# A change to a kernel

A Trainium2 kernel in raw Bass. Each change is traced through the code before it is run; then its result is given, and at the end why.

## The inputs

From the reference program:

~~~python
kernel_name = 'mk_flamingo_gated_d1_seqx_r8_2be15c'
~~~

The reference program's inputs, by name, type and shape:

~~~text
x: float32 [8, 128, 128]
ctx_1024: float32 [8, 128, 128]
g_xattn: float32 [1]
g_ffn: float32 [1]
L0_xattn_Wq: float32 [128, 128]
L0_xattn_bq: float32 [128]
L0_xattn_Wkv: float32 [128, 256]
L0_xattn_bkv: float32 [256]
L0_xattn_Wout: float32 [128, 128]
L0_xattn_bout: float32 [128]
L0_ffn_Wg: float32 [8, 128]
L0_ffn_W1: float32 [8, 512, 128]
L0_ffn_b1: float32 [8, 512]
L0_ffn_Wo: float32 [128, 256]
L0_ffn_bo: float32 [128]
~~~

## The kernel

This version passes the check below. Parts that the changes do not touch are left out, as marked.

~~~python
import concourse.bass as bass
from concourse import mybir
from contextlib import ExitStack
def flamingo_gated_block(nc, x, cT, pack1, wqkv, pack2, w1t, w1s, out):
    fp32, fp32r, u32 = mybir.dt.float32, mybir.dt.float32r, mybir.dt.uint32
    ALU, ACT, AX = mybir.AluOpType, mybir.ActivationFunctionType, mybir.AxisListType
    P, T, D = x.shape
    NH = 16
    HD = D // NH
    NG = 4
    HG = NH // NG
    GP = P // NG
# ... lines 13 to 15 left out
    LN_EPS, TOP_EPS = 1e-5, 1e-9
    T0 = 2
    RB = 4
    NP = T // 2
# ... lines 20 to 22 left out
    with es:
        def sb(name, shape, dt=fp32):
            return es.enter_context(nc.sbuf_tensor(name, shape, dt))
        def sem(name):
            return es.enter_context(nc.semaphore(name))
        xs = sb("xs", [P, T, D])
# ... lines 29 to 31 left out
        wproj = sb("wproj", [D, 3 * D])
        w1 = sb("w1", [D, NE, H2])
        w1l = sb("w1l", [D, NE, H2])
        ident = pk1[:, 0:128]
        head_mask = pk1[:, 128:132]
        row_mask = pk1[:, 132:136]
        bqc, bkc, bvc = pk1[:, 136:137], pk1[:, 137:138], pk1[:, 138:139]
        gates = pk1[:, 139:141]
        wout = pk2[:, 0:128]
        wo_in = pk2[:, 128:384]
        boutb = pk2[:, 384:512]
        bob = pk2[:, 512:640]
        wg_in = pk2[:, 640:648]
        wg_last = pk2[:, 648:656]
        iota8 = pk2[:, 656:664]
        ones_r = sb("ones_r", [P, P], fp32r)
        idle = sb("idle", [P, 512], mybir.dt.bfloat16)
        half_pow = sb("half_pow", [P, T])
        tanh_g = sb("tanh_g", [P, 2])
        wqs = sb("wqs", [D, D])
        bqs = sb("bqs", [D, 1])
        bvl = sb("bvl", [D, P])
        wout_t = sb("wout_t", [D, D])
        woT = sb("woT", [P, 2, D])
        wgT = sb("wgT", [D, NE])
        bob_t = sb("bob_t", [P, D])
        bout_t = sb("bout_t", [P, D])
        stats = sb("stats", [P, T, 6])
# ... lines 60 to 65 stand in the diff
        qk_lo = sb("qk_lo", [D, 2, 2, 2 * P], fp32r)
        q_hi_m = sb("q_hi_m", [D, 2, HG, P], fp32r)
# ... lines 68 to 77 left out
        x1 = sb("x1", [P, T, D])
        stats2 = sb("stats2", [P, 2, 6])
# ... lines 80 to 85 stand in the diff
        x_lo = sb("x_lo", [D, T, P], fp32r)
        lg = sb("lg", [P, T, NE])
# ... lines 88 to 103 left out
        w_hi = sb("w_hi", [D, NE, H2], fp32r)
# ... lines 105 to 113 left out
        ps = es.enter_context(nc.psum_tensor("ps", [P, 8, 512], fp32))
        MXB, SCB, PVB, QKB, AB, VEB = 0, 2, 4, 5, 6, 7
# ... lines 116 to 118 left out
        out_stored = [sem(f"out_stored{n}") for n in range(2)]
        pack1_loaded = sem("pack1_loaded")
# ... lines 121 to 127 stand in the diff
        pe_scores = sem("pe_scores")
        pe_values = sem("pe_values")
# ... lines 130 to 133 left out
        pe_xn2_turned = sem("pe_xn2_turned")
        pe_logits = sem("pe_logits")
        pe_hidden = sem("pe_hidden")
# ... lines 137 to 143 stand in the diff
        act_values = sem("act_values")
        act_attended = sem("act_attended")
        act_xn2 = sem("act_xn2")
        act_logits = sem("act_logits")
        act_router_exp = sem("act_router_exp")
        act_w1_high = sem("act_w1_high")
# ... lines 150 to 153 left out
        dve_v_zeroed = sem("dve_v_zeroed")
        dve_variances = sem("dve_variances")
# ... lines 156 to 162 stand in the diff
        dve_qk_low = sem("dve_qk_low")
        dve_maxima = sem("dve_maxima")
        dve_max_masked = sem("dve_max_masked")
# ... lines 166 to 172 stand in the diff
        dve_part_sums = sem("dve_part_sums")
        dve_gated_sums = sem("dve_gated_sums")
        dve_result = sem("dve_result")
        pool_constants = sem("pool_constants")
        pool_v_ones = sem("pool_v_ones")
# ... lines 178 to 184 stand in the diff
        pool_bias_residual = sem("pool_bias_residual")
        pool_residual = sem("pool_residual")
        block = es.enter_context(nc.Block())
        def bc(ap, n):
            return ap.unsqueeze(2).to_broadcast([ap.shape[0], ap.shape[1], n])
        def rep(ap, n):
# ... lines 191 to 196 stand in the diff
            flat = v_pad[:, :, :].rearrange("p b c -> p (b c)")
# ... lines 198 to 204 stand in the diff
        ROUTE = {EARLY: (2,), EARLY + 1: (3,), EARLY + 2: (4, 5), EARLY + 3: (6,), EARLY + 4: (7,), EARLY + 5: (8,),
                 EARLY + 6: (9, 10), EARLY + 7: (11,)}
        ROUTE_STAGES = 12
        steps = range(-3, T + 3)
        @block.sync
# ... lines 210 to 216 stand in the diff
                sp.dma_start(w1[:, 2 * n:2 * n + 2, :], w1t[:, 2 * n:2 * n + 2, :]).then_inc(w1_loaded[n], 16)
                sp.dma_start(w1l[:, 2 * n:2 * n + 2, :], w1s[:, 2 * n:2 * n + 2, :]).then_inc(w1_loaded[n], 16)
            for t in range(T):
                sp.wait_ge(dve_result, t + 1)
                sp.dma_start(out[t], y[:, t % 2, :]).then_inc(out_stored[t % 2], 16)
            for n in range(2):
                sp.wait_ge(out_stored[n], 16 * (T // 2))
        @block.gpsimd
        def _(pool):
            nc.gpsimd.memset(half_pow[:, :], -0.5).then_inc(pool_constants, 1)
            nc.gpsimd.memset(neg_max[:, :, :], 0.0).then_inc(pool_constants, 1)
            nc.gpsimd.memset(xn2[:, :, D - 1:D], 1.0).then_inc(pool_constants, 1)
            pool.wait_ge(pool_constants, 1)
            def inverse_deviation(n):
# ... lines 231 to 240 stand in the diff
                    pool.wait_ge(pack1_loaded, 16)
                pool.wait_ge(act_qk_high, 2 * p + 1)
                if t >= 2:
                    pool.wait_ge(pe_max_scores, 2 * (t - 1))
                nc.gpsimd.tensor_tensor(k_hi_m[:, t % 2], rep(qk_hi[:, p % 2, 1, c:c + P].bitcast(fp32), HG),
                                        bc(head_mask, P), ALU.mult).then_inc(pool_k_masked, 1)
            def queries_masked(t):
# ... lines 248 to 250 left out
                pool.wait_ge(act_qk_high, 2 * p + 2)
                nc.gpsimd.tensor_tensor(q_hi_m[:, t % 2], rep(qk_hi[:, p % 2, 0, c:c + P].bitcast(fp32), HG),
                                        bc(head_mask, P), ALU.mult).then_inc(pool_q_masked, 1)
                pool.wait_ge(dve_qk_low, 2 * p + 1)
                nc.gpsimd.tensor_tensor(q_lo_m[:, t % 2], rep(qk_lo[:, p % 2, 0, c:c + P].bitcast(fp32), HG),
                                        bc(head_mask, P), ALU.mult).then_inc(pool_q_masked, 1)
            def w1_centred(e):
                pool.wait_ge(w1_loaded[e // 2], 32)
                nc.gpsimd.tensor_tensor(w1[:, e, :], w1[:, e, :], w1l[:, e, :],
                                        ALU.subtract).then_inc(pool_w1_centred, 1)
            def w1_low(e):
                pool.wait_ge(act_w1_high, e + 1)
                nc.gpsimd.tensor_tensor(w_lo[:, e, :], w1[:, e, :], w_hi[:, e, :].bitcast(fp32),
                                        ALU.subtract).then_inc(pool_w1_low, 1)
            def expert_added(t, e):
# ... lines 266 to 268 left out
                nc.gpsimd.tensor_tensor(gacc[:, t % 2, :], gacc[:, t % 2, :], gl[:, e - 1, :],
                                        ALU.add).then_inc(pool_experts_added, 1)
# ... lines 271 to 276 stand in the diff
                                        ALU.mult).then_inc(pool_bias_residual, 1)
                pool.wait_ge(pool_bias_residual, 2 * b + 1)
                nc.gpsimd.tensor_tensor(x1[:, t:t + RB, :], x1[:, t:t + RB, :], bo_share[:, :, :],
                                        ALU.add).then_inc(pool_bias_residual, 1)
# ... lines 281 to 302 stand in the diff
                        expert_added(0, e)
            for t in range(T):
                if t == RB:
                    bias_residual(1)
                for e in range(4 if t == 0 else 1, NE - 2 if t < T - 1 else LAST_ADDED + 1):
# ... lines 308 to 313 stand in the diff
                act.wait_ge(pe_scores, 2 * t + half + 1)
                if t >= 2:
                    act.wait_ge(pe_values, 2 * (t - 2) + half + 1)
                nc.scalar.activation(probs[:, t % 2, 2 * half:2 * half + 2, :], ps[:, SCB:SCB + 2, :],
                                     ACT.Exp).then_inc(act_probs, 1)
            def logits_out(t):
                act.wait_ge(pe_logits, t + 1)
                nc.scalar.copy(lg[:, t, :], ps[:, AB, 0:NE]).then_inc(act_logits, 1)
            def router_exp(b):
                act.wait_ge(dve_routed, ROUTE_STAGES * b + 2)
# ... lines 324 to 338 stand in the diff
                    act.wait_ge(dve_v_zeroed, 1)
                if p >= 2:
                    act.wait_ge(pe_values, 4 * (p - 1))
                nc.scalar.copy(v_heads(4 * (p % 2), 4)[:, :, :, 0:HD],
                               ps[:, AB, 0:2 * P].rearrange("p (b k c) -> p b k c", b=4,
                                                            c=HD)).then_inc(act_v, 1)
            def sigmoid(n):
                if n >= 3:
                    act.wait_ge(dve_gated, 2 * (n - 2))
                for k, e in enumerate(((0, 2),) if n < LAST else ((0, 1), (1, 2))):
                    act.wait_ge(pe_hidden, n + 1 + k)
                    b = 2 * (n % 3)
                    nc.scalar.activation(sig[:, n % 3, e[0]:e[1], :], ps[:, b + e[0]:b + e[1], HH:H2],
                                         ACT.Sigmoid).then_inc(act_sigmoids, 1)
            def hidden_out(t):
# ... lines 354 to 356 left out
                nc.scalar.copy(gT[:, t % 2, :, :], ps[:, 6, 0:2 * P]).then_inc(act_gated, 1)
# ... lines 358 to 397 stand in the diff
                    if t >= 2:
                        act.wait_ge(pe_attention_out, t - 1)
                    nc.scalar.copy(attT[:, t % 2, :], ps[:, AB, 0:P]).then_inc(act_attended, 1)
                if on(i - 2):
                    t = i - 2
# ... lines 403 to 409 stand in the diff
                    sigmoid(0)
                if i == T:
                    sigmoid(3)
                if i == T + 1:
                    sigmoid(5)
                if i == T + 2:
                    sigmoid(6)
            for n in range(EARLY, T * PAIRS):
                sigmoid(n)
# ... lines 419 to 424 left out
        def _(dve):
# ... lines 426 to 430 left out
            def statistics(n):
                tiles = range(GROUPS[n], GROUPS[n + 1])
                dve.wait_ge(x_loaded[n > 0], 16)
                for t in tiles:
                    last = nc.vector.bn_stats(stats[:, t, :], xs[:, t, :])
                link(last)
                for t in tiles:
                    last = nc.vector.bn_aggr(mv[:, t, :], stats[:, t, :])
                link(last)
# ... lines 440 to 449 stand in the diff
                dve.wait_ge(act_qk_high, 2 * (p + 1))
# ... lines 451 to 457 stand in the diff
                dve.wait_ge(pe_max_scores, 2 * t + half + 1)
                if half == 0 and t >= 2:
                    dve.wait_ge(pe_maxima_turned, t - 1)
                if half == 0 and t == 0:
                    dve.wait_ge(pool_constants, 3)
                nm = neg_max[:, t % 2, :].rearrange("p (g c) -> p g c", g=NG)
                nc.vector.tensor_reduce(nm[:, 2 * half:2 * half + 2, 0:HG],
                                        ps[:, MXB:MXB + 2, :].rearrange("p g (r j) -> p g r j", r=HG),
                                        AX.X, ALU.max, negate=True).then_inc(dve_maxima, 1)
            def route(b, stages):
                t0 = RB * b
                L = lg[:, t0:t0 + RB, :]
                for k in stages:
                    if k > 0:
                        dve.wait_ge(dve_routed, ROUTE_STAGES * b + k)
                    if k == 0:
                        dve.wait_ge(act_logits, t0 + RB)
                        last = nc.vector.tensor_reduce(lmax[:, :], L, AX.X, ALU.max)
                    elif k == 1:
                        last = nc.vector.tensor_tensor(lsub[:, :, :], L, bc(lmax[:, :], NE), ALU.subtract)
                    elif k == 2:
                        dve.wait_ge(act_router_exp, b + 1)
                        if b:
                            link(nc.vector.tensor_scalar(lsub[:, :, :], pe8[:, :, :], -1.0, 1.0, ALU.mult, ALU.add))
                            link(nc.vector.reciprocal(lsub[:, :, :], lsub[:, :, :]))
                            link(nc.vector.tensor_tensor(pe8[:, :, :], pe8[:, :, :], lsub[:, :, :], ALU.mult))
                        last = nc.vector.tensor_reduce(psum8[:, :], pe8[:, :, :], AX.X, ALU.add)
                    elif k == 3:
                        last = nc.vector.reciprocal(prec8[:, :], psum8[:, :])
                    elif k == 4:
                        last = nc.vector.tensor_tensor(pr8[:, :, :], pe8[:, :, :], bc(prec8[:, :], NE), ALU.mult)
                    elif k == 5:
                        for n in range(RB):
                            last = nc.vector.max(top8[:, n, :], pr8[:, n, :])
                    elif k == 6:
                        for n in range(RB):
                            nc.vector.max_index(idx8[:, n, :], top8[:, n, :], pr8[:, n, :])
                        last = nc.vector.tensor_tensor(s2[:, :], top8[:, :, 0], top8[:, :, 1], ALU.add)
                    elif k == 7:
                        nc.vector.tensor_copy(idxf[:, :, :], idx8[:, :, 0:2])
                        last = nc.vector.tensor_scalar(s2[:, :], s2[:, :], TOP_EPS, None, ALU.add)
                    elif k == 8:
                        for n in range(2):
                            nc.vector.tensor_tensor(eq8[:, n, :, :], rep(iota8, RB), bc(idxf[:, :, n], NE),
                                                    ALU.is_equal)
                        last = nc.vector.reciprocal(r2[:, :], s2[:, :])
                    elif k == 9:
                        last = nc.vector.tensor_tensor(w2[:, :, :], top8[:, :, 0:2], bc(r2[:, :], 2), ALU.mult)
                    elif k == 10:
                        nc.vector.tensor_tensor(scomb[:, t0:t0 + RB], w2[:, :, 0], w2[:, :, 1], ALU.add)
                        for n in range(2):
                            last = nc.vector.tensor_tensor(eq8[:, n, :, :], eq8[:, n, :, :], bc(w2[:, :, n], NE),
                                                           ALU.mult)
                    else:
                        last = nc.vector.tensor_tensor(comb[:, t0:t0 + RB, :], eq8[:, 0, :, :], eq8[:, 1, :, :],
                                                       ALU.add)
                    last.then_inc(dve_routed, 1)
            def gated(n):
# ... lines 516 to 518 left out
                for e in (2 * (n % PAIRS), 2 * (n % PAIRS) + 1):
# ... lines 520 to 531 left out
                    nc.vector.scalar_tensor_tensor(dst, ps[:, 2 * (n % 3) + e % 2, 0:HH], comb[:, t, e:e + 1],
                                                   sig[:, n % 3, e % 2, :], ALU.mult,
                                                   ALU.mult).then_inc(dve_gated, 1)
                    if n == LAST and e == NE - 2:
                        dve.wait_ge(pool_experts_added, (NE - 3) * t + LAST_ADDED)
                        dve.wait_ge(dve_part_sums, T)
                        nc.vector.tensor_tensor(gb[:, :], gb[:, :], gacc[:, t % 2, :],
                                                ALU.add).then_inc(dve_part_sums, 1)
                if n == LAST - 1 or (n < LAST and n % PAIRS == PAIRS - 1):
                    dve.wait_ge(dve_gated, 2 * (n + 1))
                    nc.vector.tensor_tensor(gb[:, :], gl[:, e - 2, :], gl[:, e - 1, :],
                                            ALU.add).then_inc(dve_part_sums, 1)
            def experts_sum(t):
                if t >= 2:
                    dve.wait_ge(pe_gated_turned, t - 1)
                if t < T - 1:
                    dve.wait_ge(dve_part_sums, t + 1)
                    dve.wait_ge(pool_experts_added, (NE - 3) * (t + 1))
                    nc.vector.tensor_tensor(gsum[:, t % 2, :], gb[:, :], gacc[:, t % 2, :],
                                            ALU.add).then_inc(dve_gated_sums, 1)
                else:
                    dve.wait_ge(dve_part_sums, T + 1)
                    link(nc.vector.tensor_tensor(gb[:, :], gb[:, :], gl[:, NE - 3, :], ALU.add))
                    dve.wait_ge(dve_gated, NE * T)
                    nc.vector.tensor_tensor(gsum[:, t % 2, :], gb[:, :], gl[:, NE - 2, :],
                                            ALU.add).then_inc(dve_gated_sums, 1)
            def result(t):
# ... lines 559 to 563 left out
                nc.vector.tensor_tensor(y[:, t % 2, :], ps[:, 7, 0:D], x1[:, t, :], ALU.add).then_inc(dve_result, 1)
# ... lines 565 to 594 stand in the diff
                    if t == 0:
                        dve.wait_ge(pool_residual, 1)
                    nc.vector.tensor_tensor(x1[:, t, :], ps[:, VEB, 0:D], x1[:, t, :], ALU.add).then_inc(dve_x1, 1)
                    dve.wait_ge(dve_x1, t + 1)
                    link(nc.vector.bn_stats(stats2[:, t % 2, :], x1[:, t, :]))
# ... lines 600 to 607 stand in the diff
                    route(0, range(2, 8))
                if i == 0:
# ... lines 610 to 615 stand in the diff
                    o = ps[:, VEB, 0:2 * P].rearrange("p (k c) -> p k c", c=GP)[:, :, 0:2 * (HD + 1)].rearrange(
# ... lines 617 to 621 left out
                    nc.vector.tensor_tensor(att[:, t % 2, :].rearrange("p (k h c) -> p k h c", h=2, c=HD),
                                            o[:, :, :, 0:HD],
                                            rd.unsqueeze(3).to_broadcast([P, NH // 2, 2, HD]),
                                            ALU.mult).then_inc(dve_attended, 1)
                if on(i + 1):
# ... lines 627 to 630 left out
                    nc.vector.tensor_tensor(max_m[:, t % 2, :, :], rep(ps[:, VEB, 0:P], HG), bc(row_mask, P),
# ... lines 632 to 640 stand in the diff
                if i == T:
# ... lines 642 to 661 stand in the diff
                    gated(0)
# ... lines 663 to 671 left out
            for n in range(EARLY, T * PAIRS):
# ... lines 673 to 679 left out
                elif n % PAIRS == PAIRS - 1 and EARLY < n < LAST:
# ... lines 681 to 684 left out
        @block.tensor
# ... lines 686 to 705 stand in the diff
                last.then_inc(pe_v_projected, 1)
            def max_scores(t, half):
                n = 2 * t + half
                p, c = t // 2, P * (t % 2)
                if half == 0:
                    pe.wait_ge(act_qk_high, 2 * (p + 1))
                    pe.wait_ge(pool_k_masked, t + 1)
                if n >= 1:
                    pe.wait_ge(dve_maxima, n)
                for g in (2 * half, 2 * half + 1):
                    r = slice(GP * g, GP * (g + 1))
                    last = mm(ps[:, MXB + g % 2, :], qk_hi[r, p % 2, 0, c:c + P], k_hi_m[r, t % 2, :, :], start=True,
                              stop=True)
                last.then_inc(pe_max_scores, 1)
            def scores(t, half):
# ... lines 721 to 724 left out
                if half == 0:
                    pe.wait_ge(pool_q_masked, 2 * (t + 1))
                    pe.wait_ge(dve_qk_low, 2 * (p + 1))
                    if t == 0:
                        pe.wait_ge(dve_ones, 1)
                gs = [(ps[:, SCB + g % 2, :], slice(GP * g, GP * (g + 1))) for g in (2 * half, 2 * half + 1)]
                for o, r in gs:
                    mm(o, qk_hi[r, p % 2, 1, c:c + P], q_hi_m[r, t % 2, :, :], start=True, stop=False)
                for o, r in gs:
                    mm(o, qk_hi[r, p % 2, 1, c:c + P], q_lo_m[r, t % 2, :, :], start=False, stop=False)
                for o, r in gs:
                    mm(o, qk_lo[r, p % 2, 1, c:c + P], q_hi_m[r, t % 2, :, :], start=False, stop=False)
                if half == 0:
                    pe.wait_ge(dve_max_masked, t + 1)
                for o, r in gs:
                    last = mm(o, ones_r[r, :], max_m[r, t % 2, :, :], start=False, stop=True)
                last.then_inc(pe_scores, 1)
            def weighted(t, half):
                pe.wait_ge(act_probs, 2 * t + half + 1)
                if half == 0:
                    pe.wait_ge(act_v, t // 2 + 1)
# ... lines 746 to 749 left out
                for gp in range(2):
                    for r in range(HG):
                        last = mm(ps[GP * r:GP * (r + 1), PVB, P * gp:P * (gp + 1)], v_slot(t, half, HG * gp + r),
                                  probs[:, t % 2, 2 * half + gp, P * r:P * (r + 1)], start=(half == 0 and gp == 0),
# ... lines 754 to 762 stand in the diff
                if j == 0:
                    pe.wait_ge(dve_x_low, t + 1)
# ... lines 765 to 774 left out
                for e in (2 * j, 2 * j + 1):
                    o = ps[:, 2 * (n % 3) + e % 2, :]
                    mm(o, x_hi[:, t, :], w_hi[:, e, :], start=True, stop=False)
                    mm(o, x_hi[:, t, :], w_lo[:, e, :], start=False, stop=False)
                    last = mm(o, x_lo[:, t, :], w_hi[:, e, :], start=False, stop=True)
                    if n == LAST and e % 2 == 0:
                        last.then_inc(pe_hidden, 1)
# ... lines 782 to 787 stand in the diff
                    last = mm(ps[:, 7, 0:D], gT[:, t % 2, k, :], woT[:, k, :], start=(k == 0), stop=(k == 1))
                last.then_inc(pe_ffn_out, 1)
            def turn(t):
                pe.wait_ge(dve_gated_sums, t + 1)
                if t == 0:
                    pe.wait_ge(act_logits, T)
                else:
                    pe.wait_ge(act_gated, t)
# ... lines 796 to 817 stand in the diff
                    if on(i):
                        pe.wait_ge(dve_max_masked, i + 1)
                    mm(ps[:, VEB, 0:D], attT[:, t % 2, :], wout_t[:, :], start=True,
                       stop=True).then_inc(pe_attention_out, 1)
                if on(i - 1):
# ... lines 823 to 842 stand in the diff
                    t = i - 1
# ... lines 844 to 848 left out
                    for k in range(2):
                        last = nc.tensor.transpose(ps[:, VEB, P * k:P * (k + 1)],
                                                   o_sb[:, t % 2, P * k:P * (k + 1)], ident)
                    last.then_inc(pe_values_turned, 1)
                if on(i):
                    weighted(i, 0)
                if on(i + 1):
                    t = i + 1
                    pe.wait_ge(dve_maxima, 2 * (t + 1))
                    if t == 1:
                        pe.wait_ge(dve_bout_scaled, 1)
# ... lines 860 to 879 stand in the diff
                if i == T:
                    experts(3)
                if on(i - 2):
                    t = i - 2
                    if on(i - 1):
# ... lines 885 to 891 stand in the diff
                if i == T + 1:
# ... lines 893 to 903 left out
def kernel(**inputs):
# ... lines 905 to 909 left out
    T, P, D = x.shape
# ... lines 911 to 933 left out
    w1t = W1.transpose(2, 0, 1).copy()
    w1t[127] = b1
    w1s = np.broadcast_to(W1[:, :, 127][None], (D, NE, H2)).copy()
# ... lines 937 to 953 left out
~~~

## The check

Each version is built for the chip and then run in the instruction-level simulator with its race detector on. The run must end, and the outputs must be finite and agree with the reference within bounds. A version can fail by a data race, a semaphore race, a deadlock, NaN or inf, wrong values, a read of memory that it has not written, or a refusal by the build. The simulator fills memory that was never written with NaN and refuses most reads of bytes that still belong to an earlier tile.

## Change 1, to the kernel above

~~~diff
--- before.py
+++ after.py
@@ -60,6 +60,7 @@
         mv = sb("mv", [P, T, 2])
         var_eps = sb("var_eps", [P, T])
         rstd = sb("rstd", [P, T])
+        shift = sb("shift", [P, T])
         xn = sb("xn", [P, 4, D])
         xT = sb("xT", [D, 2, 2 * P])
         qk_hi = sb("qk_hi", [D, 2, 2, 2 * P], fp32r)
@@ -80,6 +81,7 @@
         mv2 = sb("mv2", [P, 2, 2])
         var2 = sb("var2", [P, 2])
         rstd2 = sb("rstd2", [P, 2])
+        shift2 = sb("shift2", [P, 2])
         xn2 = sb("xn2", [P, 2, D])
         xn2T = sb("xn2T", [D, 2, P])
         x_hi = sb("x_hi", [D, T, P], fp32r)
@@ -121,7 +123,8 @@
         pack2_loaded = sem("pack2_loaded")
         wqkv_loaded = sem("wqkv_loaded")
         pe_xn_turned = sem("pe_xn_turned")
-        pe_projected = sem("pe_projected")
+        pe_keys = sem("pe_keys")
+        pe_queries = sem("pe_queries")
         pe_v_projected = sem("pe_v_projected")
         pe_max_scores = sem("pe_max_scores")
         pe_maxima_turned = sem("pe_maxima_turned")
@@ -137,7 +140,11 @@
         pe_gated_turned = sem("pe_gated_turned")
         pe_ffn_out = sem("pe_ffn_out")
         act_tanh = sem("act_tanh")
+        act_xn = sem("act_xn")
         act_xT = sem("act_xT")
+        act_normed2 = sem("act_normed2")
+        act_out_weights = sem("act_out_weights")
+        act_ffn_weights = sem("act_ffn_weights")
         act_qk_high = sem("act_qk_high")
         act_v = sem("act_v")
         act_probs = sem("act_probs")
@@ -156,7 +163,7 @@
         dve_wq_scaled = sem("dve_wq_scaled")
         dve_bq_scaled = sem("dve_bq_scaled")
         dve_ones = sem("dve_ones")
-        dve_out_weights = sem("dve_out_weights")
+        dve_v_bias = sem("dve_v_bias")
         dve_bout_scaled = sem("dve_bout_scaled")
         dve_ffn_weights = sem("dve_ffn_weights")
         dve_xn = sem("dve_xn")
@@ -166,7 +173,6 @@
         dve_attended = sem("dve_attended")
         dve_x1 = sem("dve_x1")
         dve_variance2 = sem("dve_variance2")
-        dve_xn2 = sem("dve_xn2")
         dve_x_low = sem("dve_x_low")
         dve_routed = sem("dve_routed")
         dve_gated = sem("dve_gated")
@@ -178,7 +184,9 @@
         pool_rstd = sem("pool_rstd")
         pool_k_masked = sem("pool_k_masked")
         pool_q_masked = sem("pool_q_masked")
+        pool_shift = sem("pool_shift")
         pool_rstd2 = sem("pool_rstd2")
+        pool_shift2 = sem("pool_shift2")
         pool_w1_centred = sem("pool_w1_centred")
         pool_w1_low = sem("pool_w1_low")
         pool_experts_added = sem("pool_experts_added")
@@ -191,6 +199,10 @@
             return ap.unsqueeze(1).to_broadcast([ap.shape[0], n, ap.shape[1]])
         def on(t):
             return 0 <= t < T
+        def queries_bank(p):
+            return SCB + 1 if p == 0 else QKB
+        def xn_bank(p):
+            return PVB if p == 0 else QKB
         def v_heads(b, n):
             return v_pad[:, b:b + n, 0:256].rearrange("p b (k c) -> p b k c", c=GP)
         def v_slot(t, half, k):
@@ -198,7 +210,8 @@
             at = (t % 4) * 2 * VB + 256 * half + GP * k
             return flat[:, at:at + GP]
         GROUPS = (0, T0, 2 * T0, T)
-        FILL = (16, 4, 8, 4)
+        FILL = (12, 4, 8, 6)
+        REST = 3
         LAST = T * PAIRS - 1
         LAST_ADDED = 3
         EARLY = 7
@@ -210,7 +223,6 @@
         def _(sp):
             sp.dma_start(xs[:, 0:T0], x[:, 0:T0]).then_inc(x_loaded[0], 16)
             sp.dma_start(pk1[:, :], pack1).then_inc(pack1_loaded, 16)
-            sp.dma_start(wproj[:, :], wqkv).then_inc(wqkv_loaded, 16)
             sp.dma_start(xs[:, T0:T], x[:, T0:T]).then_inc(x_loaded[1], 16)
             sp.dma_start(pk2[:, :], pack2).then_inc(pack2_loaded, 16)
             for n in range(PAIRS):
@@ -231,10 +243,14 @@
                 g = slice(GROUPS[n], GROUPS[n + 1])
                 pool.wait_ge(dve_variances, n + 1)
                 nc.gpsimd.tensor_tensor(rstd[:, g], var_eps[:, g], half_pow[:, g], ALU.pow).then_inc(pool_rstd, 1)
+                if n:
+                    pool.wait_ge(pool_rstd, n + 1)
+                    nc.gpsimd.tensor_tensor(shift[:, g], mv[:, g, 0], rstd[:, g], ALU.mult).then_inc(pool_shift, 1)
+                    pool.wait_ge(pool_shift, 2 * n - 1)
+                    nc.gpsimd.tensor_scalar(shift[:, g], shift[:, g], -1.0, None, ALU.mult).then_inc(pool_shift, 1)
             inverse_deviation(0)
             pool.wait_ge(dve_v_zeroed, 1)
             nc.gpsimd.memset(v_heads(0, 8)[:, :, :, HD:HD + 1], 1.0).then_inc(pool_v_ones, 1)
-            inverse_deviation(1)
             def keys_masked(t):
                 p, c = t // 2, P * (t % 2)
                 if t == 0:
@@ -271,6 +287,8 @@
             def bias_residual(b):
                 t = RB * b
                 pool.wait_ge(dve_routed, ROUTE_STAGES * (b + 1))
+                if b == 0:
+                    pool.wait_ge(act_ffn_weights, 2)
                 if b:
                     pool.wait_ge(pool_bias_residual, 2 * b)
                 nc.gpsimd.tensor_tensor(bo_share[:, :, :], rep(bob_t[:, :], RB), bc(scomb[:, t:t + RB], D),
@@ -281,22 +299,29 @@
             for i in steps:
                 if on(i + 1):
                     queries_masked(i + 1)
-                if i == 0:
-                    pool.wait_ge(dve_bout_scaled, 1)
-                    nc.gpsimd.tensor_tensor(x1[:, :, :], xs[:, :, :], rep(bout_t[:, :], T),
-                                            ALU.add).then_inc(pool_residual, 1)
+                if on(i):
+                    w1_centred(i)
+                if on(i + 2):
+                    keys_masked(i + 2)
+                if i == -2:
+                    inverse_deviation(1)
+                if i == -1:
+                    inverse_deviation(2)
                 if on(i - 2):
                     t = i - 2
                     pool.wait_ge(dve_variance2, t + 1)
                     nc.gpsimd.tensor_tensor(rstd2[:, t % 2:t % 2 + 1], var2[:, t % 2:t % 2 + 1],
                                             half_pow[:, 0:1], ALU.pow).then_inc(pool_rstd2, 1)
-                if on(i + 2):
-                    keys_masked(i + 2)
-                if i == -2:
-                    inverse_deviation(2)
+                    pool.wait_ge(pool_rstd2, t + 1)
+                    nc.gpsimd.tensor_scalar(shift2[:, t % 2:t % 2 + 1], mv2[:, t % 2, 0:1],
+                                            rstd2[:, t % 2:t % 2 + 1], -1.0, ALU.mult,
+                                            ALU.mult).then_inc(pool_shift2, 1)
                 if on(i):
-                    w1_centred(i)
                     w1_low(i)
+                if i == 0:
+                    pool.wait_ge(dve_bout_scaled, 1)
+                    nc.gpsimd.tensor_tensor(x1[:, :, :], xs[:, :, :], rep(bout_t[:, :], T),
+                                            ALU.add).then_inc(pool_residual, 1)
                 if i == T:
                     bias_residual(0)
                     for e in range(1, 4):
@@ -308,6 +333,7 @@
                     expert_added(t, e)
         @block.scalar
         def _(act):
+            act.dma_start(wproj[:, :], wqkv).then_inc(wqkv_loaded, 16)
             act.dma_start(cts[:, 0:T0], cT[:, 0:T0]).then_inc(ctx_loaded[0], 16)
             act.dma_start(cts[:, T0:T], cT[:, T0:T]).then_inc(ctx_loaded[1], 16)
             def exp(t, half):
@@ -324,15 +350,27 @@
                 nc.scalar.activation(pe8[:, :, :], lsub[:, :, :],
                                      ACT.Sigmoid if b else ACT.Exp).then_inc(act_router_exp, 1)
             def high_parts(p):
-                act.wait_ge(pe_projected, p + 1)
                 if p == 0:
+                    act.wait_ge(pe_keys, 1)
                     act.wait_ge(pack1_loaded, 16)
-                    act.wait_ge(dve_bq_scaled, 1)
+                else:
+                    act.wait_ge(pe_queries, p + 1)
                 if p >= 2:
                     act.wait_ge(pe_scores, 4 * (p - 1))
-                for k in (1, 0):
-                    nc.scalar.activation(qk_hi[:, p % 2, k, :], ps[:, QKB, 2 * k * P:2 * (k + 1) * P], ACT.Identity,
-                                         bias=(bqs[:, :], bkc)[k]).then_inc(act_qk_high, 1)
+                nc.scalar.activation(qk_hi[:, p % 2, 1, :], ps[:, QKB, 2 * P:4 * P], ACT.Identity,
+                                     bias=bkc).then_inc(act_qk_high, 1)
+                if p == 0:
+                    act.wait_ge(pe_queries, 1)
+                    act.wait_ge(dve_bq_scaled, 1)
+                nc.scalar.activation(qk_hi[:, p % 2, 0, :], ps[:, queries_bank(p), 0:2 * P], ACT.Identity,
+                                     bias=bqs[:, :]).then_inc(act_qk_high, 1)
+            def normalized(t):
+                if t in GROUPS:
+                    act.wait_ge(pool_shift, 2 * GROUPS.index(t))
+                if t >= 4:
+                    act.wait_ge(pe_xn_turned, t // 2 - 1)
+                nc.scalar.activation(xn[:, t % 4, :], xs[:, t, :], ACT.Identity, bias=shift[:, t:t + 1],
+                                     scale=rstd[:, t:t + 1]).then_inc(act_xn, 1)
             def values_in(p):
                 act.wait_ge(pe_v_projected, p + 1)
                 if p == 0:
@@ -358,40 +396,62 @@
             for i in steps:
                 if on(i):
                     exp(i, 0)
+                if i % 2 == 0 and on(i + 2):
+                    high_parts((i + 2) // 2)
+                    values_in((i + 2) // 2)
+                if i % 2 == 1 and on(i + 3):
+                    p = (i + 3) // 2
+                    act.wait_ge(pe_xn_turned, p + 1)
+                    if p >= 2:
+                        act.wait_ge(pe_queries, p - 1)
+                    nc.scalar.copy(xT[:, p % 2, :], ps[:, xn_bank(p), 0:2 * P]).then_inc(act_xT, 1)
                 if on(i - 1):
                     t = i - 1
                     act.wait_ge(pe_values, 2 * (t + 1))
                     if t >= 2:
                         act.wait_ge(pe_values_turned, t - 1)
                     nc.scalar.copy(o_sb[:, t % 2, :], ps[:, PVB, 0:2 * P]).then_inc(act_values, 1)
+                if i == T:
+                    sigmoid(1)
                 if on(i - 3):
                     logits_out(i - 3)
-                if i == T:
-                    sigmoid(1)
-                if i % 2 == 0 and on(i + 2):
-                    high_parts((i + 2) // 2)
-                    values_in((i + 2) // 2)
                 if i == -2:
+                    normalized(2)
+                    normalized(3)
                     nc.scalar.activation(tanh_g[:, :], gates, ACT.Tanh).then_inc(act_tanh, 1)
+                if i == -1:
+                    act.wait_ge(pack2_loaded, 16)
+                    act.wait_ge(act_tanh, 1)
+                    nc.scalar.activation(wout_t[:, :], wout, ACT.Copy,
+                                         scale=tanh_g[:, 0:1]).then_inc(act_out_weights, 1)
+                    nc.scalar.activation(woT[:, :, :].rearrange("p k d -> p (k d)"), wo_in, ACT.Copy,
+                                         scale=tanh_g[:, 1:2]).then_inc(act_ffn_weights, 1)
+                    nc.scalar.activation(bob_t[:, :], bob, ACT.Copy,
+                                         scale=tanh_g[:, 1:2]).then_inc(act_ffn_weights, 1)
+                if i >= -1 and on(i + 5):
+                    normalized(i + 5)
                 if on(i):
+                    act.wait_ge(pool_w1_centred, i + 1)
+                    nc.scalar.copy(w_hi[:, i, :], w1[:, i, :]).then_inc(act_w1_high, 1)
                     exp(i, 1)
                 if i == T - 2:
                     router_exp(0)
                 if i == T - 1:
                     nc.scalar.activation(table[:, :], tanh_g[:, 0:1], ACT.Sigmoid)
-                if on(i):
-                    act.wait_ge(pool_w1_centred, i + 1)
-                    nc.scalar.copy(w_hi[:, i, :], w1[:, i, :]).then_inc(act_w1_high, 1)
                 if i == T:
                     sigmoid(2)
                 if i == T + 1:
                     sigmoid(4)
-                if i % 2 == 1 and on(i + 3):
-                    p = (i + 3) // 2
-                    act.wait_ge(pe_xn_turned, p + 1)
-                    if p >= 2:
-                        act.wait_ge(pe_projected, p - 1)
-                    nc.scalar.copy(xT[:, p % 2, :], ps[:, QKB, 0:2 * P]).then_inc(act_xT, 1)
+                if on(i - 2):
+                    t = i - 2
+                    act.wait_ge(pool_shift2, t + 1)
+                    if t == 0:
+                        act.wait_ge(pool_constants, 3)
+                    if t >= 2:
+                        act.wait_ge(pe_xn2_turned, t - 1)
+                    nc.scalar.activation(xn2[:, t % 2, 0:D - 1], x1[:, t, 0:D - 1], ACT.Identity,
+                                         bias=shift2[:, t % 2:t % 2 + 1],
+                                         scale=rstd2[:, t % 2:t % 2 + 1]).then_inc(act_normed2, 1)
                 if on(i - 1):
                     t = i - 1
                     act.wait_ge(pe_attended_turned, t + 1)
@@ -403,7 +463,6 @@
                     act.wait_ge(pe_xn2_turned, t + 1)
                     if t >= 2:
                         act.wait_ge(pe_logits, t - 1)
-                        act.wait_ge(dve_x_low, t - 1)
                     nc.scalar.copy(xn2T[:, t % 2, :], ps[:, AB, 0:P]).then_inc(act_xn2, 1)
                     nc.scalar.copy(x_hi[:, t, :], ps[:, AB, 0:P]).then_inc(act_xn2, 1)
                 if i == T - 1:
@@ -440,10 +499,8 @@
                 nc.vector.tensor_scalar(var_eps[:, tiles[0]:tiles[-1] + 1], mv[:, tiles[0]:tiles[-1] + 1, 1],
                                         LN_EPS, None, ALU.add).then_inc(dve_variances, 1)
             def normalized(t):
-                if t in GROUPS:
-                    dve.wait_ge(pool_rstd, 1 + GROUPS.index(t))
-                if t >= 4:
-                    dve.wait_ge(pe_xn_turned, t // 2 - 1)
+                if t == 0:
+                    dve.wait_ge(pool_rstd, 1)
                 nc.vector.tensor_scalar(xn[:, t % 4, :], xs[:, t, :], mv[:, t, 0:1], rstd[:, t:t + 1],
                                         ALU.subtract, ALU.mult).then_inc(dve_xn, 1)
             def low_parts(p):
@@ -451,7 +508,8 @@
                 if p >= 2:
                     dve.wait_ge(pe_scores, 4 * (p - 1))
                 for k in range(2):
-                    nc.vector.scalar_tensor_tensor(qk_lo[:, p % 2, k, :], ps[:, QKB, 2 * k * P:2 * (k + 1) * P],
+                    nc.vector.scalar_tensor_tensor(qk_lo[:, p % 2, k, :],
+                                                   ps[:, (queries_bank(p), QKB)[k], 2 * k * P:2 * (k + 1) * P],
                                                    (bqs[:, :], bkc)[k], qk_hi[:, p % 2, k, :].bitcast(fp32),
                                                    ALU.add, ALU.subtract).then_inc(dve_qk_low, 1)
             def maxima(t, half):
@@ -565,30 +623,25 @@
             nc.vector.memset(idle[:, :], 0.0).then_inc(dve_idle_zeroed, 1)
             nc.vector.memset(v_pad[:, :, :], 0.0).then_inc(dve_v_zeroed, 1)
             statistics(0)
+            normalized(0)
+            normalized(1)
             dve.wait_ge(wqkv_loaded, 16)
             nc.vector.tensor_scalar(wqs[:, :], wproj[:, 0:D], SCALE, None, ALU.mult).then_inc(dve_wq_scaled, 1)
-            normalized(0)
-            normalized(1)
             dve.wait_ge(pack1_loaded, 16)
             nc.vector.tensor_scalar(bqs[:, :], bqc, SCALE, None, ALU.mult).then_inc(dve_bq_scaled, 1)
+            statistics(1)
             nc.vector.tensor_scalar(ones_r[:, :], ident, 0.0, 1.0, ALU.mult, ALU.add).then_inc(dve_ones, 1)
+            dve.wait_ge(dve_ones, 1)
+            nc.vector.tensor_scalar(bvl[:, :], ones_r[:, :].bitcast(fp32), bvc, None, ALU.mult).then_inc(dve_v_bias, 1)
             dve.wait_ge(dve_bq_scaled, 1)
             for i in steps:
+                if on(i - 3):
+                    t = i - 3
+                    dve.wait_ge(act_xn2, 2 * (t + 1))
+                    nc.vector.tensor_tensor(x_lo[:, t, :], ps[:, AB, 0:P], x_hi[:, t, :].bitcast(fp32),
+                                            ALU.subtract).then_inc(dve_x_low, 1)
                 if on(i + 1):
                     maxima(i + 1, 0)
-                if i == 0:
-                    dve.wait_ge(pack2_loaded, 16)
-                    dve.wait_ge(act_tanh, 1)
-                    nc.vector.tensor_scalar(wout_t[:, :], wout, tanh_g[:, 0:1], None,
-                                            ALU.mult).then_inc(dve_out_weights, 1)
-                    nc.vector.tensor_scalar(bvl[:, :], ones_r[:, :].bitcast(fp32), bvc, None,
-                                            ALU.mult).then_inc(dve_out_weights, 1)
-                if i == 1:
-                    nc.vector.tensor_scalar(woT[:, :, :].rearrange("p k d -> p (k d)"), wo_in, tanh_g[:, 1:2], None,
-                                            ALU.mult).then_inc(dve_ffn_weights, 1)
-                    nc.vector.tensor_scalar(bob_t[:, :], bob, tanh_g[:, 1:2], None,
-                                            ALU.mult).then_inc(dve_ffn_weights, 1)
-                    nc.vector.tensor_tensor(wgT[:, :], wg_in, wg_last, ALU.subtract).then_inc(dve_ffn_weights, 1)
                 if on(i - 2):
                     t = i - 2
                     dve.wait_ge(pe_attention_out, t + 1)
@@ -600,8 +653,6 @@
                     link(nc.vector.bn_aggr(mv2[:, t % 2, :], stats2[:, t % 2, :]))
                     nc.vector.tensor_scalar(var2[:, t % 2:t % 2 + 1], mv2[:, t % 2, 1:2], LN_EPS, None,
                                             ALU.add).then_inc(dve_variance2, 1)
-                if i == -2:
-                    statistics(1)
                 if on(i + 1):
                     maxima(i + 1, 1)
                 if i == T - 1:
@@ -610,6 +661,7 @@
                     dve.wait_ge(pe_value_bias, 1)
                     nc.vector.scalar_tensor_tensor(bout_t[:, :], boutb, tanh_g[:, 0:1], ps[:, VEB, 0:D], ALU.mult,
                                                    ALU.add).then_inc(dve_bout_scaled, 1)
+                    nc.vector.tensor_tensor(wgT[:, :], wg_in, wg_last, ALU.subtract).then_inc(dve_ffn_weights, 1)
                 if on(i - 1):
                     t = i - 1
                     dve.wait_ge(pe_values_turned, t + 1)
@@ -632,9 +684,7 @@
                                             ALU.mult).then_inc(dve_max_masked, 1)
                 if i % 2 == 0 and on(i + 2):
                     low_parts((i + 2) // 2)
-                if i == -2:
-                    normalized(2)
-                    normalized(3)
+                if i == -1:
                     statistics(2)
                 if i == T - 1:
                     route(0, range(8, ROUTE_STAGES))
@@ -642,20 +692,6 @@
                     gated(1)
                 if i == T + 1:
                     gated(4)
-                if on(i - 2):
-                    t = i - 2
-                    dve.wait_ge(pool_rstd2, t + 1)
-                    if t >= 2:
-                        dve.wait_ge(pe_xn2_turned, t - 1)
-                    nc.vector.tensor_scalar(xn2[:, t % 2, 0:D - 1], x1[:, t, 0:D - 1], mv2[:, t % 2, 0:1],
-                                            rstd2[:, t % 2:t % 2 + 1], ALU.subtract, ALU.mult).then_inc(dve_xn2, 1)
-                if on(i + 4) and i >= 0:
-                    normalized(i + 4)
-                if on(i - 3):
-                    t = i - 3
-                    dve.wait_ge(act_xn2, 2 * (t + 1))
-                    nc.vector.tensor_tensor(x_lo[:, t, :], xn2T[:, t % 2, :], x_hi[:, t, :].bitcast(fp32),
-                                            ALU.subtract).then_inc(dve_x_low, 1)
                 if i == T - 2:
                     route(0, range(0, 2))
                 if i == T - 1:
@@ -686,20 +722,23 @@
         def _(pe):
             mm = nc.tensor.matmul
             def project(p):
-                pe.wait_ge(act_xT, p + 1)
                 if p < 2:
                     pe.wait_ge(ctx_loaded[p], 16)
+                if p >= 1:
+                    pe.wait_ge(act_xT, p + 1)
                 c0 = cts[:, 2 * p:2 * p + 2, :].rearrange("d t p -> d (t p)")
-                mm(ps[:, QKB, 2 * P:4 * P], wproj[:, D:2 * D], c0, start=True, stop=True)
+                mm(ps[:, QKB, 2 * P:4 * P], wproj[:, D:2 * D], c0, start=True, stop=True).then_inc(pe_keys, 1)
                 if p == 0:
                     pe.wait_ge(dve_wq_scaled, 1)
-                mm(ps[:, QKB, 0:2 * P], wqs[:, :], xT[:, p % 2, :], start=True, stop=True).then_inc(pe_projected, 1)
-                if p >= 3:
-                    pe.wait_ge(act_logits, 2 * p - 4)
+                    pe.wait_ge(act_xT, p + 1)
+                mm(ps[:, queries_bank(p), 0:2 * P], wqs[:, :], xT[:, p % 2, :], start=True,
+                   stop=True).then_inc(pe_queries, 1)
+                if p == 1:
+                    pe.wait_ge(act_v, 1)
                 elif p == 2:
                     pe.wait_ge(act_attended, 1)
-                elif p == 1:
-                    pe.wait_ge(act_v, 1)
+                elif p >= 3:
+                    pe.wait_ge(dve_x_low, 2 * p - 4)
                 for n in range(2):
                     last = mm(ps[:, AB, n * P:(n + 1) * P], cts[:, 2 * p + n, :], wproj[:, 2 * D:3 * D], start=True,
                               stop=True)
@@ -754,9 +793,10 @@
                                   stop=(half == 1 and gp == 1))
                 last.then_inc(pe_values, 1)
             def logits(t):
-                pe.wait_ge(act_xn2, 2 * (t + 1))
+                pe.wait_ge(dve_x_low, t + 1)
+                pe.wait_ge(act_v, min((t + 3) // 2 + 2, NP))
                 if t == 0:
-                    pe.wait_ge(dve_ffn_weights, 3)
+                    pe.wait_ge(dve_ffn_weights, 1)
                 mm(ps[:, AB, 0:NE], xn2T[:, t % 2, :], wgT[:, :], start=True, stop=True).then_inc(pe_logits, 1)
             def experts(n):
                 t, j = n // PAIRS, n % PAIRS
@@ -782,6 +822,8 @@
                 last.then_inc(pe_hidden, 1)
             def down(t):
                 pe.wait_ge(act_gated, t + 1)
+                if t == 0:
+                    pe.wait_ge(act_ffn_weights, 2)
                 if t >= 1:
                     pe.wait_ge(dve_result, t)
                 for k in range(2):
@@ -796,22 +838,35 @@
                 for k in range(2):
                     last = nc.tensor.transpose(ps[:, 6, P * k:P * (k + 1)], gsum[:, t % 2, P * k:P * (k + 1)], ident)
                 last.then_inc(pe_gated_turned, 1)
-            def keep_busy(n):
+            def keep_busy(n, bank):
                 for _ in range(n):
-                    mm(ps[:, VEB, :], idle[:, 0:P], idle[:, :], start=True, stop=True)
+                    mm(ps[:, bank, :], idle[:, 0:P], idle[:, :], start=True, stop=True)
             pe.wait_ge(dve_idle_zeroed, 1)
-            keep_busy(FILL[0])
+            keep_busy(FILL[0], VEB)
             pe.wait_ge(pack1_loaded, 16)
             pe.wait_ge(wqkv_loaded, 16)
             for i in steps:
                 if on(i + 1):
                     max_scores(i + 1, 0)
                 if i == -1:
-                    keep_busy(FILL[2])
+                    keep_busy(FILL[2], VEB)
                 if i == T:
                     experts(1)
                 if on(i):
                     scores(i, 0)
+                if i % 2 == 0 and on(i + 2):
+                    project((i + 2) // 2)
+                if i % 2 == 1 and on(i + 3):
+                    p = (i + 3) // 2
+                    if p == 0:
+                        pe.wait_ge(dve_xn, 2)
+                    else:
+                        pe.wait_ge(act_xn, 2 * p)
+                        pe.wait_ge(dve_qk_low, 2 * p)
+                    for n in range(2):
+                        last = nc.tensor.transpose(ps[:, xn_bank(p), n * P:(n + 1) * P], xn[:, (2 * p + n) % 4, :],
+                                                   ident)
+                    last.then_inc(pe_xn_turned, 1)
                 if on(i - 2):
                     t = i - 2
                     pe.wait_ge(act_attended, t + 1)
@@ -823,20 +878,19 @@
                     weighted(i - 1, 1)
                 if on(i - 3):
                     logits(i - 3)
-                if on(i + 1):
-                    max_scores(i + 1, 1)
-                if i == -1:
-                    keep_busy(FILL[3])
                 if i == T:
                     experts(2)
                 if i == T + 1:
                     experts(4)
-                if i % 2 == 0 and on(i + 2):
-                    project((i + 2) // 2)
+                if on(i + 1):
+                    max_scores(i + 1, 1)
+                if i == -1:
+                    keep_busy(FILL[3], VEB)
                 if on(i):
                     scores(i, 1)
                 if i == 0:
-                    pe.wait_ge(dve_out_weights, 2)
+                    pe.wait_ge(act_out_weights, 1)
+                    pe.wait_ge(dve_v_bias, 1)
                     pe.wait_ge(dve_max_masked, 1)
                     mm(ps[:, VEB, 0:D], bvl[:, :], wout_t[:, :], start=True, stop=True).then_inc(pe_value_bias, 1)
                 if on(i - 1):
@@ -860,20 +914,10 @@
                     elif t >= 2:
                         pe.wait_ge(dve_attended, t - 1)
                     nc.tensor.transpose(ps[:, VEB, 0:P], neg_max[:, t % 2, :], ident).then_inc(pe_maxima_turned, 1)
-                if i % 2 == 1 and on(i + 3):
-                    p = (i + 3) // 2
-                    pe.wait_ge(dve_xn, 2 * p + 2)
-                    if p >= 1:
-                        pe.wait_ge(dve_qk_low, 2 * p)
-                    for n in range(2):
-                        last = nc.tensor.transpose(ps[:, QKB, n * P:(n + 1) * P], xn[:, (2 * p + n) % 4, :], ident)
-                    last.then_inc(pe_xn_turned, 1)
-                    if p == 0:
-                        keep_busy(FILL[1])
                 if on(i - 1):
                     t = i - 1
                     pe.wait_ge(dve_attended, t + 1)
-                    pe.wait_ge(act_v, min(i // 2 + 2, NP) if i >= 0 else 1)
+                    pe.wait_ge(act_v, min(i // 2 + 2, NP))
                     if t >= 2:
                         pe.wait_ge(act_logits, t - 1)
                     nc.tensor.transpose(ps[:, AB, 0:P], att[:, t % 2, :], ident).then_inc(pe_attended_turned, 1)
@@ -885,7 +929,9 @@
                         pe.wait_ge(act_attended, i)
                     else:
                         pe.wait_ge(act_logits, t)
-                    pe.wait_ge(dve_xn2, t + 1)
+                    if on(i):
+                        keep_busy(REST, AB)
+                    pe.wait_ge(act_normed2, t + 1)
                     nc.tensor.transpose(ps[:, AB, 0:P], xn2[:, t % 2, :], ident).then_inc(pe_xn2_turned, 1)
                 if i == T - 1:
                     experts(0)
~~~

### Trace

**Step 1. Hunks in order.**
- New SBUF `shift` [P,T] and `shift2` [P,2].
- Semaphores: `pe_projected` becomes `pe_keys` and `pe_queries`. `act_xn`, `act_normed2`, `act_out_weights`, `act_ffn_weights`, `dve_v_bias`, `pool_shift` and `pool_shift2` arrive. `dve_out_weights` and `dve_xn2` go.
- `queries_bank(0)` is bank 3 and `xn_bank(0)` is bank 4; otherwise both are bank 5. FILL changes; REST=3.
- The `wproj` load moves to the ACT queue.
- Pool: `shift` and `shift2` computed, blocks reordered, `act_ffn_weights` wait.
- ACT: split `high_parts`, tiles 2 to 7 normalised, `wout_t`, `woT`, `bob_t` scaled, `xn2` written, reorder.
- DVE: loses those, `bvl` before the loop, `x_lo` read from bank AB, `wgT` at i=0.
- PE: split projection, turns moved, new waits, `keep_busy(REST, AB)`.

The RB blocks and `w1_centred(i)` over experts fit T=8, NP=4, NE=8; steps are -3..10.

**Step 2. First projection.** At i=-3 PE waits `dve_xn` 2, which DVE's tiles 0 and 1 give, and turns into bank 4. ACT copies `xT` and gives `act_xT` 1. At i=-2 keys go to bank 5, queries to bank 3 after `dve_wq_scaled` and `act_xT` 1, and values to bank 6. ACT reads bank 5 after `pe_keys` 1, while PE writes other banks. `low_parts(0)` waits `act_qk_high` 2 and indexes `(queries_bank(p), QKB)[k]`, so k=0 reads bank 3 and k=1 bank 5.

May `scores(0,0)` overwrite bank 3 early? It waits `dve_qk_low` 2. `weighted(0,0)` in bank 4 follows PE's own wait on `act_xT` 1. Its start at gp=0 clears each quadrant's bits, as the Trainium skill (PSUM) states, so gp=1 overwrites instead of adding to the old transpose.

**Step 3. Later projections.** p=1 at i=-1 waits `act_xn` 2 (tiles 2 and 3) and `dve_qk_low` 2; p=3 waits 6 and 6. `project` for p≥1 waits `act_xT` p+1 before it writes bank 5. The `xT` slot at p=2 waits `pe_queries` 1, the reader of slot 0. ACT's joint read waits `pe_queries` p+1, later on PE than the keys matmul. These counts agree.

**Step 4. `shift`.** Group 1: `pool_rstd` 2, multiply gives `pool_shift` 1, wait 2·1-1=1, negate gives 2. Group 2 waits 3 and ends at 4. ACT's tile 2 waits 2·1 and tile 4 waits 2·2. Is `xs` loaded for ACT, which has no `x_loaded` wait? `statistics(1)` waits `x_loaded[1]`, then `dve_variances`, Pool, `pool_shift`. Tile 4 overwrites slot 0 after `pe_xn_turned` 1; tiles 6 and 7 wait 2, and p=1 read slots 2 and 3. The form x·rstd − mean·rstd is equal up to rounding.

**Step 5. Start-up deadlock?** Pool at i=-2 runs `keys_masked(0)`, needing `act_qk_high` 1, before `inverse_deviation(1)`. ACT's `high_parts(0)` precedes its `normalized(2)`, so that holds. At i=-1 ACT's `normalized(4)` needs `pool_shift` 4, hence `statistics(2)`, which DVE reaches after `maxima(0,1)` and the mask. Those need PE's turn of `neg_max`; PE before that needs `act_xn` 2 and `dve_qk_low` 2, both from i=-2. The `xT` copy for p=1 precedes `normalized(4)` on ACT. No cycle.

**Step 6. Steps 0 to 4, order.** At i=0 `project(1)` needs `act_xT` 2 and `act_v` 1, both earlier. The value-bias matmul needs `act_out_weights` 1 from ACT i=-1. ACT's `w_hi(0)` now precedes `exp(0,1)` and needs Pool's `w1_centred(0)`, behind `queries_masked(1)`; the printed part needs `act_qk_high` 2 and `dve_qk_low` 1. Its lines 248 to 250 are left out. At i=2 Pool's `keys_masked(4)` needs `act_qk_high` 5, early on ACT in that step, before ACT waits `pool_shift2` 1. At i=4 `project(3)` needs `dve_x_low` 2; DVE's first work there is `x_lo(1)`, needing `act_xn2` 4 from the end of ACT i=3. Progress holds.

**Step 7. Bank AB.** Step 2: values p=2 wait `act_attended` 1, and the attended turn waits `act_v` 3. Then `act_attended` 2, three idle matmuls, and the `xn2` turn. ACT makes both copies; DVE waits `act_xn2` 2 and reads; `logits(0)` waits `dve_x_low` 1 and `act_v` min(3//2+2,4)=3. Step 4: values p=3 wait `dve_x_low` 2, `logits(1)` waits `act_v` 4, and the attended turn of t=3 waits `act_logits` 2.

Could `keep_busy(REST, AB)` hit a reader? It stands after `pe.wait_ge(act_attended, i)`; that attended turn itself waited for the previous logits copy, which followed `x_lo`. In steps 8 and 9 `on(i)` is false. At i=9 the turn waits `act_logits` 7, and `turn(0)` waits 8. Bank AB stays ordered.

**Step 8. `xn2` on ACT.** ACT reads `x1`, `rstd2` and `shift2` after `pool_shift2`; Pool waited `dve_variance2`, after DVE's `x1`. Column D-1 is covered by `pool_constants` 3.

Pool now reads `mv2`; may DVE's `bn_aggr` for t+2 overwrite the slot? At step t+4 DVE first waits `act_xn2` 2(t+2) for `x_lo(t+1)`. That follows `act_normed2` t+2, hence `pool_shift2` t+2. Likewise Pool rewriting `rstd2` and `shift2` for t waits `dve_variance2` t+1, behind `x_lo(t-1)`, behind `act_normed2` t, past ACT's read of t-2.

`bias_residual(0)` changes `x1` tiles 0 to 3, which ACT now reads. It waits `dve_routed` 12, behind `act_logits` 4, behind all four normalisations. Block 1 stands behind `act_logits` 8. The dropped `dve_x_low` wait for `xn2T` guarded a DVE read that is gone.

**Step 9. Moved weights.** DVE lost its waits on `pack2_loaded` and `act_tanh`. Before reading `boutb` and `tanh_g` it waits `pe_value_bias` 1; PE waited `act_out_weights` 1, and ACT waited both. `wgT` follows on DVE, and `logits(0)` waits `dve_ffn_weights` 1, its only increment now. `down(0)` and `bias_residual(0)` wait `act_ffn_weights` 2, both increments. `bvl` is built after `dve_ones` and `pack1_loaded`, and PE waits `dve_v_bias` 1.

**Step 10. Operands and tail.** ACT takes scale and bias as [P,1] pointers per the Trainium skill (ScalarE); Pool's new operands are all SBUF. DVE's `x_lo` has one PSUM input. `sigmoid(1)` at i=8 needs `experts(1)`, which PE meets before `logits(5)`, so moving it ahead of `logits_out(5)` makes no loop. The banks for experts 1 and 2 are guarded in lines 765 to 774, which are left out.

**Step 11. Forecast.** No fault is found on the printed lines. The riskiest new access is Pool's read of `mv2` against `bn_aggr` two tiles later; `dve.wait_ge(act_xn2, 2 * (t + 1))` at the head of the DVE step closes it. A pass is expected, with doubt left in the unseen waits.

Verdict before the run: it passes the check (chance of passing: 83 in 100).

### Result

The version passed the check. It also gave the right result on a Trainium2 chip.

## Why change 1 passed

A near version deadlocked:

~~~text
DeadlockException: Deadlock detected!
simulate(): machine quiescent with 9 timeline(s) still parked — deadlock:
  Core 0: PE waits for ACT, ACT waits for PE.
  Core 0: PE is stuck at I-1395 (EventSemaphore, just before kernel.py:867): act_xn (Sem131) is 3 and must be >= 4. ACT I-396 (Activation, kernel.py:372) would add 1, but comes 3 instructions after I-391, where ACT is stuck; 2 more instructions would add to it.
  Core 0: ACT is stuck at I-391 (EventSemaphore, just before kernel.py:407): pe_xn_turned (Sem113) is 2 and must be >= 3. PE I-1397 (Matmult, kernel.py:867) would add 1, but comes 2 instructions after I-1395, where PE is stuck; 1 more instruction would add to it.
[cut]
~~~

From that version to this one:

~~~diff
--- before.py
+++ after.py
@@ -429,6 +429,6 @@
                     nc.scalar.activation(bob_t[:, :], bob, ACT.Copy,
                                          scale=tanh_g[:, 1:2]).then_inc(act_ffn_weights, 1)
-                if i >= 0 and on(i + 4):
-                    normalized(i + 4)
+                if i >= -1 and on(i + 5):
+                    normalized(i + 5)
                 if on(i):
                     act.wait_ge(pool_w1_centred, i + 1)
~~~

The tight place is the ring between PE and ACT over `xn` and `xT`. Normalising tiles 2 to 7 now sits on ACT, the engine that also copies the turned result. At i=1 PE turns pair p=2 and waits `pe.wait_ge(act_xn, 2 * p)`, that is 4. ACT's copy in that step waits `act.wait_ge(pe_xn_turned, p + 1)`, that is 3, and stands before the `normalized` call of the step. The fourth `act_xn` must therefore come from an earlier ACT step.

`if i >= -1 and on(i + 5):` gives it. Tiles 2 and 3 at i=-2 make 2, tile 4 at i=-1 makes 3, tile 5 at i=0 makes 4. For p=3 at i=3, tiles 6 and 7 come at i=1 and i=2 and make 6. Running ahead does not spoil the four slots: tiles 4 and 5 wait `pe_xn_turned` 1, tiles 6 and 7 wait 2, both reached by i=-1.

The near version used `i + 4` from i=0, so tile 5 fell to i=1, behind the copy. Its message shows `act_xn` at 3 against 4 and `pe_xn_turned` at 2 against 3, each missing increment behind the other engine's wait. The rule, an engine's waits block its later instructions, comes from the code's order and the message.

The trace in hindsight. The forecast was right. Steps 3 to 5 carry most of the relevant case, but incompletely: step 3 counts p=1 and p=3 and omits p=2, and step 5 closes the cycle at i=-1 alone, where tiles 2 and 3 suffice. The trip i=1, where the near version stopped with `act_xn` 3 of 4, was not traced, so the deciding order of the `xT` copy and `normalized(5)` stayed unchecked. Step 6 leaned on `queries_masked` with lines left out, and step 10 left the guards before the expert matmuls open. The simulator pass settles those doubts for the check; the chip run reports only a right result.

To carry over. When a producer moves onto the engine that also consumes the partner's answer, count for every trip, the middle pair included, whether the increments the partner needs are issued before the engine's own wait on that partner.
